# A change to a kernel

A Trainium2 kernel in raw Bass. Each change is traced through the code before it is run; then its result is given, and at the end why.

## The inputs

From the reference program:

~~~python
kernel_name = 'mk_lm_tower_d2_tok_ids512_r4_a0b03f'
~~~

The reference program's inputs, by name, type and shape:

~~~text
x: int32 [4, 512]
itok_BS_0_4999: int32 [4, 512]
fside_BS_numeric_value: float32 [4, 512]
mask_BS_i1_0: int32 [4, 512]
L0_tok_event_table: float32 [5000, 128]
L0_tok_value_table: float32 [1250, 128]
L0_tok_w1: float32 [1, 64]
L0_tok_b1: float32 [64]
L0_tok_w2: float32 [64, 128]
L0_tok_b2: float32 [128]
L0_attn_Wq: float32 [128, 128]
L0_attn_bq: float32 [128]
L0_attn_Wk: float32 [128, 128]
L0_attn_bk: float32 [128]
L0_attn_Wv: float32 [128, 128]
L0_attn_bv: float32 [128]
L0_attn_Wo: float32 [128, 128]
L0_attn_bo: float32 [128]
L0_ffn_Wq: float32 [128, 1024]
L0_ffn_bq: float32 [1024]
L0_ffn_keys: float32 [8, 2, 64, 64]
L0_ffn_w_down: float32 [4096, 128]
L0_ffn_w_up: float32 [4096, 128]
L1_attn_w_q: float32 [128, 512]
L1_attn_w_k: float32 [128, 512]
L1_attn_w_v: float32 [128, 512]
L1_attn_w_out: float32 [512, 128]
L1_attn_b_out: float32 [128]
L1_ffn_gate_weight: float32 [128, 16]
L1_ffn_w1: float32 [16, 128, 128]
L1_ffn_b1: float32 [16, 128]
L1_ffn_w2: float32 [16, 128, 128]
L1_ffn_b2: float32 [16, 128]
~~~

## The kernel

This version passes the check below. Parts that the changes do not touch are left out, as marked.

~~~python
import concourse.bass as bass
from concourse import mybir
from contextlib import ExitStack
def tower(nc, x_idx, val_idx, num_rows, mask_idx, event_table, value_table, tok_w1, tok_b1, tok_w2b2,
          a0_wqkv, a0_bqkv, a0_wo, a0_bo, pk_wqT, pk_bq, pk_keys, pk_down, pk_up,
          a1_wq, a1_wk, a1_wv, a1_wo, a1_bo, moe_gate, moe_w1, moe_b1, moe_w2, moe_b2, out):
    F32, F16, F32R = mybir.dt.float32, mybir.dt.float16, mybir.dt.float32r
    I32, U32, U16 = mybir.dt.int32, mybir.dt.uint32, mybir.dt.uint16
    ALU, ACT, AX = mybir.AluOpType, mybir.ActivationFunctionType, mybir.AxisListType
    ds = bass.ds
    P = 128
    B, S, D = 4, 512, 128
    TPB = S // P
    NT = B * TPB
    EPS = 1e-5
    HD = tok_w1.shape[0]
    H = 8
    UNITS = H * TPB
    DH0 = D // H
    AUG = 32
    HPG = P // AUG
    DH1 = 64
    NK, TOP = 64, 8
    HK = H * TOP
    NU, NV = 128, 32
    HALF = P // 2
    GT = 16
    GP = HALF // GT
    T2 = HALF // 2
    P_UNIT = 1024.0
    NG = NV // 4
    IG = 4
    NE, CAP = 16, S // 16 * 2
    EP = 32
    EMB = (0, 4, 5, 6)
    VD, VP = GP - 1, GP + 1
    LOGITS = (0, 1, 6)
    KEY_BANKS = (1, 2, 3, 0)
    FIRST_QKV = (4, 5, 6, 7)
    DRAIN_QKV = (7, 6, 0, 1)
    EARLY_GATHERS = 13
    KT_EARLY = 4
    GATED = 10
    with ExitStack() as ctx:
        def sb(name, shape, dt=F32):
            return ctx.enter_context(nc.sbuf_tensor(name, shape, dt))
        def sem(name):
            return ctx.enter_context(nc.semaphore(name))
        bank = [ctx.enter_context(nc.psum_tensor(f"bank{i}", [P, 512], F32))[:, :] for i in range(2)]
        quad = ctx.enter_context(nc.psum_tensor("quad", [P, 4, 512], F32))
        bank += [quad[:, i, :] for i in range(4)]
        bank += [ctx.enter_context(nc.psum_tensor(f"bank{i}", [P, 512], F32))[:, :] for i in (6, 7)]
# ... lines 53 to 58 left out
        def h_tile(t):
            return h[:, ds(t * D, D)]
# ... lines 61 to 83 left out
        class Scope:
            def __init__(self):
                self.stack = ExitStack()
            def sb(self, name, shape, dt=F32):
                return self.stack.enter_context(nc.sbuf_tensor(name, shape, dt))
            def close(self):
                self.stack.close()
# ... lines 91 to 123 left out
        HALF_UNITS = UNITS // 2
        R_BANK = (7, 2)
# ... lines 126 to 133 left out
        both = [P, TPB * H // 2, 2, AUG]
# ... lines 135 to 165 left out
        sC.close()
        def half(q):
            return slice(q * UNITS // 2, (q + 1) * UNITS // 2)
        def weigh_args(t, c, k, weights):
            tok = slice(c * GT + k * GT // 2, c * GT + (k + 1) * GT // 2)
            return (vals.rearrange("p v (q t) -> p v q t", q=2)[:, :, :, tok],
                    relu_in_t[:, t % 2].rearrange("p v (q t) -> p v q t", q=2)[:, :, :, tok],
                    weights.rearrange("p (t q v) -> p v q t", q=2, v=NV), ALU.mult)
        def xnT_tile(t):
            return xnT[:, (t % TPB) * P:(t % TPB + 1) * P]
        sD = Scope()
        mD = AttentionMemory("a1", sD, 2)
        oT1 = sD.sb("oT1", [P, H, S])
        wo1 = sD.sb("wo1", [P, H, D])
        wq1 = wd_t[:, 0:512]
        QP = H // 2
        NP1 = QP + H + TPB
        wk1 = wd_t[:, 1024:2048]
        wv1 = wd_t[:, 2048:2560]
        sD.close()
        sE = Scope()
        w1_flat = wu_t[:, 0:NE * P]
        w2_flat = wu_t[:, NE * P:NE * (P + D)]
        w1e = w1_flat.rearrange("p (e f) -> p e f", e=NE)
        w2e = w2_flat.rearrange("p (e f) -> p e f", e=NE)
        xnT_all = sE.sb("xnT_all", [P, B * S])
# ... lines 192 to 212 left out
            def __init__(self, n):
                self.var = sem(n + "_var_ready")
                self.rstd = sem(n + "_rstd_ready")
                self.xn = sem(n + "_xn_ready")
                self.ps = sem(n + "_xnT_in_psum")
                self.sb = sem(n + "_xnT_in_sbuf")
        lnB, lnC, lnD, lnE = LN("lnB"), LN("lnC"), LN("lnD"), LN("lnE")
        class ATT:
            def __init__(self, n, mem, oT, group, scale):
                self.mem, self.oT, self.group, self.scale = mem, oT, group, scale
                self.groups = H // group
# ... lines 224 to 235 left out
        a0, a1 = ATT("a0", mB, oT0, HPG, 1.0), ATT("a1", mD, oT1, 1, DH1 ** -0.5)
# ... lines 237 to 246 left out
        z_rdy, ij_rdy, p_done = sem("z_inverted"), sem("ij_ready"), sem("p_scaled")
        uv_rdy, p_split = sem("uv_ready"), sem("p_split")
        m8_rdy, pair_rdy, b8_rdy, bi_rdy, bab_rdy = sem("first_max"), sem("pair_scores"), sem("pair_max"), sem("pair_index"), sem("pair_position")
        z_sum, z_rec, ext_step, one_v_rdy = sem("z_summed"), sem("z_reciprocal"), sem("one_of_eight_steps"), sem("one_v_ready")
        uvpT_ps, uvpT_sb, onehot = sem("uvpT_in_psum"), sem("uvpT_in_sbuf"), sem("onehot_ready")
        g_ps, g_cp, vals_rdy, vals_pool = sem("g_in_psum"), sem("g_copied"), sem("vals_ready"), sem("vals_by_pool")
        in_ps, relu_rdy = sem("inner_in_psum"), sem("relu_ready")
        ffn_ps, ffn_add = sem("ffn_in_psum"), sem("ffn_added")
        lg_ps, lg_exp_in, lg_exp, aff_rdy = sem("gate_in_psum"), sem("gate_exp_in"), sem("gate_exp"), sem("aff_ready")
        affT_ps, affT_sb, gT_rdy, gN_ps, gN_rdy = sem("affT_in_psum"), sem("affT_in_sbuf"), sem("gT_ready"), sem("gN_in_psum"), sem("gN_ready")
        hid_ps, hid_sb, y_ps, y_add, b2_ps = sem("hid_in_psum"), sem("hid_ready"), sem("y_in_psum"), sem("y_added"), sem("b2_in_psum")
        seq_done = sem("sequence_done")
        y0_sb, ld_wo1 = sem("y0_in_sbuf"), sem("ld_wo1")
        block = ctx.enter_context(nc.Block())
        @block.sync
        def _(sp):
            sp.dma_start(idx_e[:], x_idx).then_inc(ld_idx, 16)
            sp.dma_start(idx_v[:], val_idx).then_inc(ld_idx, 16)
            sp.dma_start(mask_i[:], mask_idx).then_inc(ld_tok, 16)
            sp.dma_start(num_b, num_rows.partition_broadcast(HD)).then_inc(ld_tok, 16)
            sp.dma_start(w1c[:], tok_w1).then_inc(ld_tok, 16)
            sp.dma_start(b1c[:], tok_b1).then_inc(ld_tok, 16)
            sp.dma_start(w2b2[:], tok_w2b2).then_inc(ld_tok, 16)
            sp.dma_start(bo0[:], a0_bo).then_inc(ld_a0, 16)
            sp.dma_start(bo1[:], a1_bo).then_inc(ld_a1, 16)
            sp.dma_start(gate_w[:], moe_gate).then_inc(ld_moe, 16)
            sp.dma_start(b1e[:], moe_b1).then_inc(ld_moe, 16)
            sp.dma_start(bq_s[:], pk_bq).then_inc(ld_pk, 16)
            sp.dma_start(b2e[:], moe_b2).then_inc(ld_moe, 16)
            sp.dma_start(wqkv0[:], a0_wqkv).then_inc(ld_a0, 16)
            sp.dma_start(bqkv0[:], a0_bqkv.partition_broadcast(P)).then_inc(ld_a0, 16)
            sp.dma_start(wo0[:], a0_wo.rearrange("p (g d) -> p g d", g=H // HPG)).then_inc(ld_a0, 16)
            sp.dma_start(wqT_s, pk_wqT.rearrange("p (h d) -> p h d", h=H)).then_inc(ld_pk, 16)
            sp.dma_start(keys_s, pk_keys.rearrange("p (h d) -> p h d", h=H)).then_inc(ld_pk, 16)
            sp.wait_ge(h_ready, B)
            sp.dma_start(wd_t[:], pk_down).then_inc(ld_exp, 16)
            sp.dma_start(wu_t[:], pk_up).then_inc(ld_exp, 16)
            sp.wait_ge(relu_rdy, NT * NV // IG)
            sp.dma_start(wq1, a1_wq).then_inc(ld_a1, 16)
            sp.dma_start(wk1, a1_wk).then_inc(ld_a1, 16)
            sp.dma_start(wv1, a1_wv).then_inc(ld_a1, 16)
            sp.wait_ge(ffn_add, NT)
            sp.dma_start(wo1[:], a1_wo.rearrange("p (h d) -> p h d", h=H)).then_inc(ld_wo1, 16)
            sp.dma_start(w1_flat, moe_w1).then_inc(ld_moe, 16)
            sp.dma_start(w2_flat, moe_w2).then_inc(ld_moe, 16)
            for n, b in enumerate((1, 2, 3, 0)):
                sp.wait_ge(seq_done, n + 1)
                sp.dma_start(out[b].rearrange("(j p) d -> p j d", p=P),
                             h[:, b * S:(b + 1) * S].rearrange("p (j d) -> p j d", j=TPB)).then_inc(out_dma, 16)
            sp.wait_ge(out_dma, 16 * B)
        @block.gpsimd
        def _(pool):
            nc.gpsimd.memset(ident[:], 0.0)
            nc.gpsimd.memset(ones[:], 1.0)
            nc.gpsimd.memset(mhalf[:], -0.5)
# ... lines 302 to 305 left out
            def gather(first, stop):
                for n in range(first, stop):
                    t, (rows, idx, table) = n // 2, ((ev_rows, idx_e, event_table), (vv_rows, idx_v, value_table))[n % 2]
                    nc.gpsimd.indirect_dma_start(
                        out=rows[:, t * D:(t + 1) * D], out_offset=None, in_=table,
                        in_offset=bass.IndirectOffsetOnAxis(ap=idx[:, t:t + 1].bitcast(U32), axis=0)).then_inc(gath[t // TPB], 16)
            pool.wait_ge(ld_idx, 32)
            gather(0, EARLY_GATHERS)
            def rstd_step(ln, i, n):
                pool.wait_ge(ln.var, i + 1)
                nc.gpsimd.tensor_tensor(rstd[:, 0:n], veps[:, 0:n], mhalf[:, 0:n], ALU.pow).then_inc(ln.rstd, 1)
            def spread_sums(b, g):
                pool.wait_ge(a0.rc, 2 * b + g + 1)
                if not (isinstance(b, int) and b == 0 and g == 0):
                    pool.wait_ge(rT_ps, 2 * b + g)
                for_rows = [P, HPG, TPB, AUG]
                nc.gpsimd.tensor_tensor(mB.rspread[:].rearrange("p j a n -> p a j n"),
                                        mB.rrec[:, g * HALF_UNITS:(g + 1) * HALF_UNITS].rearrange("p (a j) -> p a j", j=TPB)
                                        .unsqueeze(3).to_broadcast(for_rows),
                                        ones[:, 0:AUG].unsqueeze(1).unsqueeze(1).to_broadcast(for_rows),
                                        ALU.mult).then_inc(r_spread, 1)
            def normalise(a, b):
                m = a.mem
                for s in range(UNITS):
                    pool.wait_ge(a.rc, b * UNITS + s + 1)
                    if s >= 3:
                        pool.wait_ge(a.tr, b * UNITS + s - 2)
                    nc.gpsimd.tensor_tensor(m.en[:, s % 3, :], m.e[:, s % 3, :],
                                            m.rrec[:, s % 4:s % 4 + 1].to_broadcast([P, S]),
                                            ALU.mult).then_inc(a.nr, 1)
            rstd_step(lnB, 0, TPB)
            gather(EARLY_GATHERS, 2 * NT)
            spread_sums(0, 0)
            with pool.Fori(0, B - 1) as b:
                rstd_step(lnB, b + 1, TPB)
                spread_sums(b, 1)
                spread_sums(b + 1, 0)
            spread_sums(B - 1, 1)
            rstd_step(lnC, 0, TPB)
            nc.gpsimd.iota(iota_u[:], [[1, NU], [0, 2]], base=0, channel_multiplier=0,
                           allow_small_or_imprecise_dtypes=True)
            nc.gpsimd.iota(iota8[:], [[1, TOP], [0, HK]], base=0, channel_multiplier=0,
                           allow_small_or_imprecise_dtypes=True)
# ... lines 349 to 351 left out
            nc.gpsimd.tensor_scalar(iota_v[:], iota_u[:, 0:NV], 0.5, None, ALU.add)
            nc.gpsimd.memset(psp[:], 0.0).then_inc(consts, 1)
            def weigh_second(t):
                for n, (c, k, slot) in enumerate(((0, 0, 2), (0, 1, 0), (1, 1, 1), (2, 1, 0), (3, 1, 1))):
                    pool.wait_ge(g_cp, t * VP + n + 1)
                    if n == 0:
                        pool.wait_ge(relu_rdy, (t + 1) * NG)
                        pool.wait_ge(onehot, (t + 1) * GP)
                    nc.gpsimd.tensor_tensor(*weigh_args(t, c, k, g_sb[:, slot, :])).then_inc(vals_pool, 1)
            def split_p(t):
                both = [P, 2, HK]
                pool.wait_ge(z_rdy, t + 1)
                nc.gpsimd.tensor_tensor(p32[:].rearrange("p (h k) -> p h k", h=H), pe_[:],
                                        pz[:, 2].unsqueeze(2).to_broadcast([P, H, TOP]), ALU.mult).then_inc(p_done, 1)
                pool.drain()
                if t:
                    pool.wait_ge(uvpT_ps, t)
                nc.gpsimd.tensor_copy(uvp[:, 2], p32[:].unsqueeze(1).to_broadcast(both))
                pool.drain()
                nc.gpsimd.tensor_tensor(uvp[:, 3], p32[:].unsqueeze(1).to_broadcast(both), uvp[:, 2],
                                        ALU.subtract).then_inc(p_split, 1)
            def normalise_xn(i):
                if i:
                    pool.wait_ge(lnC.ps, i * TPB)
                pool.drain()
                for j in range(TPB):
                    last = nc.gpsimd.tensor_scalar(xn[:, j, :], h_tile(i * TPB + j), mv[:, j, 0:1], rstd[:, j:j + 1],
                                                   ALU.subtract, ALU.mult)
                last.then_inc(lnC.xn, 1)
            split_p(0)
            split_p(1)
            for t in range(NT):
                weigh_second(t)
                if t % TPB == 0 and t // TPB + 1 < B:
                    rstd_step(lnC, t // TPB + 1, TPB)
                    normalise_xn(t // TPB + 1)
                if t + 2 < NT:
                    split_p(t + 2)
            rstd_step(lnD, 0, TPB)
            with pool.Fori(0, B - 1) as b:
                normalise(a1, b)
                rstd_step(lnD, b + 1, TPB)
            normalise(a1, B - 1)
            with pool.Fori(0, B) as b:
                rstd_step(lnE, b, TPB)
        @block.scalar
        def _(act):
            def copy_xnT(ln, i, n=S, src=None, dst=None):
                act.wait_ge(ln.ps, i + 1)
                nc.scalar.copy(xnT[:, 0:n] if dst is None else dst,
                               bank[7][:, 0:n]).then_inc(ln.sb, 1)
            def copy_rT(b, g):
                act.wait_ge(rT_ps, 2 * b + g + 1)
                nc.scalar.copy(mB.rT[:], bank[R_BANK[g]][:, :]).then_inc(rT_sb, 1)
            def attention(a, b, next_ln=None, n=None, dst=None, tail=None, early_ln=None):
                m = a.mem
                def exp(s):
                    act.wait_ge(a.mx, b * UNITS + s + 1)
                    if s >= 3:
                        act.wait_ge(a.tr if a is a0 else a.nr, b * UNITS + s - 2)
                    sum_at = s if a is a0 else s % 4
                    nc.scalar.activation(m.e[:, s % 3, :], bank[LOGITS[s % 3]][:, :], ACT.Exp,
                                         bias=m.negmax[:, s % 4:s % 4 + 1],
                                         accum_out=m.rowsum[:, sum_at:sum_at + 1]).then_inc(a.ex, 1)
                def expT_hi(s):
                    hd, j = s // TPB, s % TPB
                    act.wait_ge(a.tr, b * UNITS + s + 1)
                    if j == 0 and hd >= 2:
                        act.wait_ge(a.pv, b * UNITS + TPB * (hd - 1))
                    nc.scalar.copy(m.eT[:, hd % 2, 0, :, j * P:(j + 1) * P],
                                   bank[2 + s % 2].rearrange("p (c n) -> p c n", c=TPB)).then_inc(a.hi, 1)
                def outT(g):
                    act.wait_ge(a.pv, b * UNITS + TPB * a.group * (g + 1))
                    nc.scalar.copy(a.oT[:, g, :], bank[4 + g % 2]).then_inc(a.ots, 1)
                for s in range(UNITS + 9):
                    if s < UNITS:
                        exp(s)
                    if 0 <= s - 3 < UNITS:
                        expT_hi(s - 3)
                    done = s - 8
                    if a is not a0 and done > 0 and done % (TPB * a.group) == 0:
                        outT(done // (TPB * a.group) - 1)
                    if a is a0 and s == HALF_UNITS + 5:
                        copy_rT(b, 0)
                    if s == UNITS + 4 and next_ln is not None:
                        copy_xnT(next_ln, b + 1 if n is None else n, dst=dst)
# ... lines 438 to 445 left out
            def copy_kT(b, n):
                act.wait_ge(augT_ps, b * 2 * H + n + 1)
                nc.scalar.copy(mB.kT[:, 0, n, :], bank[n % 4][:, :]).then_inc(augT_act, 1)
            def heads0(b, before=None):
                act.wait_ge(qkv_sb, b * TPB + TPB)
# ... lines 451 to 459 left out
                act.wait_ge(k_aug_rdy, b + 1)
                nc.scalar.copy(k_st[:, half(0), :, 0, :].bitcast(F32R), k_aug[:, half(0)].unsqueeze(2).to_broadcast(both)).then_inc(st_hi, 1)
                act.wait_ge(sig2, b + 1)
                nc.scalar.activation(st0[:, 2], st0[:, 1], ACT.Sqrt).then_inc(sigma, 1)
                nc.scalar.copy(k_st[:, half(1), :, 0, :].bitcast(F32R), k_aug[:, half(1)].unsqueeze(2).to_broadcast(both)).then_inc(st_hi, 1)
                nc.scalar.activation(table_out[:, 1:2], ones[0:1, 0:1], ACT.Exp)
                act.wait_ge(nf, b + 1)
# ... lines 467 to 470 left out
                for q in range(2):
                    nc.scalar.copy(q_st[:, half(q), 0:2, :].bitcast(F32R), q_aug[:, half(q)].unsqueeze(2).to_broadcast(both)).then_inc(st_hi, 1)
                for n in range(KT_EARLY, H):
                    copy_kT(b, n)
# ... lines 475 to 479 left out
                for n in range(0, H, 2):
                    act.wait_ge(augT_ps, b * 2 * H + H + n + 1)
                    nc.scalar.copy(mB.qT[:, n, :], bank[n % 4][:, :]).then_inc(augT_act, 1)
            act.wait_ge(consts, 1)
            copy_xnT(lnB, 0)
            for n in range(2):
                act.wait_ge(kw_ps, n + 1)
                nc.scalar.copy(keyw[:, n * 512:(n + 1) * 512], bank[KEY_BANKS[n]][:, :]).then_inc(kw_sb, 1)
            act.wait_ge(kb_zero, 1)
            for n in range(2):
                act.wait_ge(kw_ps, n + 3)
                nc.scalar.copy(keyb[0:1, n * 512:(n + 1) * 512], bank[KEY_BANKS[2 + n]][0:1, :]).then_inc(kw_sb, 1)
            heads0(0)
            with act.Fori(0, B - 1) as b:
                attention(a0, b, early_ln=lnB)
                heads0(b + 1, b)
            def copy_xnT_tile(t):
                copy_xnT(lnC, t, P, dst=xnT_tile(t))
            def copy_scores(t):
                if t >= 2:
                    act.wait_ge(idx_rdy, t - 1)
                for q in range(2):
                    act.wait_ge(sc_ps, t * 2 + q + 1)
                    nc.scalar.copy(sc[:, t % 2, 4 * q:4 * q + 4].rearrange("p h a n -> p (h a n)"),
                                   bank[q][:, :]).then_inc(sc_sb, 1)
            def relu_inner(t, first, last):
                if first == 0 and t >= 2:
                    act.wait_ge(vals_rdy, (t - 1) * VD)
                    act.wait_ge(vals_pool, (t - 1) * VP)
                for g in range(first, last):
                    act.wait_ge(in_ps, t * NG + g + 1)
                    nc.scalar.activation(relu_in_t[:, t % 2, IG * g:IG * g + IG, :],
                                         bank[g % 2][:, :].rearrange("p (v t) -> p v t", v=IG),
                                         ACT.Relu, scale=1.0 / P_UNIT).then_inc(relu_rdy, 1)
            def expand_indices(t):
                act.wait_ge(idx_rdy, t + 1)
                if t:
                    act.wait_ge(ij_rdy, t)
                for s in range(2):
                    each = i8[:, :, s, :].rearrange("p h a -> p a h").unsqueeze(3).to_broadcast([P, TOP, H, TOP])
                    if s:
                        last = nc.scalar.activation(i8e[:, s], each, ACT.Identity, bias=middle[:, 0:1])
                    else:
                        nc.scalar.mul(i8e[:, s], each, 2.0)
                last.then_inc(i8e_rdy, 1)
            def softmax_exp(t):
                act.wait_ge(best, t + 1)
                nc.scalar.activation(pe_[:], pe_[:], ACT.Exp).then_inc(pexp, 1)
            def copy_uvpT(t):
                act.wait_ge(uvpT_ps, t + 1)
                if t >= 2:
                    act.wait_ge(onehot, (t - 1) * GP)
                for q in range(2):
                    rows = slice(q * HALF, (q + 1) * HALF)
                    src = uvpT16[rows, :, q * HALF:(q + 1) * HALF]
                    nc.scalar.copy(uv[rows, t % 2], src[:, 0:2])
                    last = nc.scalar.copy(psp[rows, t % 2, :, :, q, :].rearrange("p t k a -> p k t a"),
                                          src[:, 2:4].rearrange("p k (t a) -> p k t a", a=2))
                last.then_inc(uvpT_sb, 1)
            def copy_weights(t, first, last):
                for c in range(first, last):
                    act.wait_ge(g_ps, t * GP + c + 1)
                    if c == 0:
                        nc.scalar.copy(g_sb[:, 2, :], quad[:, 0, :]).then_inc(g_cp, 1)
                    if c >= 2:
                        act.wait_ge(vals_pool, t * VP + c)
                    nc.scalar.copy(g_sb[:, c % 2, :], quad[:, 2 * (c % 2) + 1, :]).then_inc(g_cp, 1)
            def first_scores(s):
                if s == UNITS + 4:
                    copy_xnT_tile(0)
                if s == UNITS + 6:
                    copy_scores(0)
# ... lines 552 to 582 left out
            def heads1(b):
                for n in range(NP1):
                    act.wait_ge(p1_ps, b * NP1 + n + 1)
                    src = bank[n % 4][:, :]
                    if n < QP:
                        nc.scalar.mul(mD.qT[0:DH1, 2 * n, :], src[0:DH1, :], a1.scale)
                        nc.scalar.mul(mD.qT[DH1:P, 2 * n + 1, :], src[DH1:P, :], a1.scale).then_inc(p1_hi, 1)
                    elif n < QP + H:
                        nc.scalar.copy(mD.kT[:, 0, n - QP, :], src).then_inc(p1_hi, 1)
                    else:
                        nc.scalar.copy(mD.v[:, n - QP - H, :, 0:DH1],
                                       src.rearrange("p (h d) -> p h d", h=H)).then_inc(p1_hi, 1)
# ... lines 595 to 604 left out
            def gelu(b, e):
                act.wait_ge(hid_ps, b * NE + e + 1)
                if isinstance(b, int) and b == 0 and e < 2:
                    pass
                else:
                    act.wait_ge(y_ps, b * NE + e - 1)
                nc.scalar.activation(hidT[:, e % 2, :], bank[e % 2][:, :], ACT.Gelu_apprx_tanh,
                                     bias=b1e[:, e:e + 1]).then_inc(hid_sb, 1)
            def keep_y0(e):
                act.wait_ge(y_ps, e + 1)
                nc.scalar.copy(y0[:, e, :], bank[2 + e % 2]).then_inc(y0_sb, 1)
            gelu(0, 0)
            act.wait_ge(affT_ps, 1)
            nc.scalar.copy(affT, bank[7][:, :]).then_inc(affT_sb, 1)
            for e in range(1, NE):
                gelu(0, e)
                keep_y0(e - 1)
                if e == GATED + 1:
                    act.wait_ge(gN_ps, 1)
                    nc.scalar.copy(gN, bank[6][:, :]).then_inc(gN_rdy, 1)
            keep_y0(NE - 1)
            with act.Fori(1, B) as b:
# ... lines 627 to 629 left out
        def _(dve):
            V = nc.vector
            def ln_stats(ln, first, n):
                for j in range(n):
                    V.bn_stats(stats[:, j, :], h_tile(first + j))
                dve.drain()
                for j in range(n):
                    V.bn_aggr(mv[:, j, :], stats[:, j, :])
                dve.drain()
                V.tensor_scalar(veps[:, 0:n], mv[:, 0:n, 1], EPS, None, ALU.add).then_inc(ln.var, 1)
            def ln_scale(ln, i, first, n):
                if ln is lnE and i:
                    dve.wait_ge(ln.ps, i)
                dve.wait_ge(ln.rstd, i + 1)
                for j in range(n):
                    last = V.tensor_scalar(xn[:, j, :], h_tile(first + j), mv[:, j, 0:1], rstd[:, j:j + 1],
                                           ALU.subtract, ALU.mult)
                last.then_inc(ln.xn, 1)
            def layer_norm(ln, i, first, n):
                ln_stats(ln, first, n)
                ln_scale(ln, i, first, n)
            def outT0(b, g):
                dve.wait_ge(rT_sb, 2 * b + g + 1)
                dve.wait_ge(a0.pv, b * UNITS + (g + 1) * HALF_UNITS)
                V.tensor_tensor(oT0[:, g, :], bank[4 + g % 2], mB.rT[:], ALU.mult).then_inc(a0.ots, 1)
            def attention(a, b, next_ln=None, n=None, early_ln=None, drained=None):
                m = a.mem
                n = b + 1 if n is None else n
                def rowmax(s):
                    dve.wait_ge(a.qk, b * UNITS + s + 1)
                    V.tensor_reduce(m.negmax[:, s % 4:s % 4 + 1], bank[LOGITS[s % 3]][:, :], AX.X, ALU.max,
                                    negate=True).then_inc(a.mx, 1)
                def invert(s):
                    dve.wait_ge(a.ex, b * UNITS + s + 1)
                    if s >= 4:
                        dve.wait_ge(a.nr, b * UNITS + s - 3)
                    V.reciprocal(m.rrec[:, s % 4:s % 4 + 1], m.rowsum[:, s % 4:s % 4 + 1]).then_inc(a.rc, 1)
                def invert_half(g):
                    dve.wait_ge(a.ex, b * UNITS + (g + 1) * HALF_UNITS)
                    cols = slice(g * HALF_UNITS, (g + 1) * HALF_UNITS)
                    V.reciprocal(m.rrec[:, cols], m.rowsum[:, cols]).then_inc(a.rc, 1)
                def expT_lo(s):
                    hd, j = s // TPB, s % TPB
                    dve.wait_ge(a.hi, b * UNITS + s + 1)
                    part = m.eT[:, hd % 2, :, :, j * P:(j + 1) * P]
                    V.tensor_tensor(part[:, 1], bank[2 + s % 2].rearrange("p (c n) -> p c n", c=TPB),
                                    part[:, 0].bitcast(F32), ALU.subtract).then_inc(a.lo, 1)
# ... lines 677 to 697 left out
            def residual(a, b):
                dve.wait_ge(a.proj, b + 1)
                V.tensor_tensor(h[:, ds(b * S, S)], h[:, ds(b * S, S)], bank[6], ALU.add).then_inc(a.add, 1)
# ... lines 701 to 710 left out
            def embed_numbers(b):
                dve.wait_ge(emb_ps, b + 1)
                V.tensor_tensor(h[:, b * S:(b + 1) * S].rearrange("p (j d) -> p j d", j=TPB),
                                bank[EMB[b]][:, :].rearrange("p (j d) -> p j d", j=TPB),
                                mask_f[:, b * TPB:(b + 1) * TPB].unsqueeze(2).to_broadcast([P, TPB, D]),
                                ALU.mult).then_inc(emb_masked, 1)
            def embed(b):
                span = slice(b * S, (b + 1) * S)
                dve.wait_ge(gath[b], 16 * 2 * TPB)
                V.tensor_tensor(ev_rows[:, span], ev_rows[:, span], vv_rows[:, span], ALU.add)
                dve.drain()
                V.tensor_tensor(h[:, span], h[:, span], ev_rows[:, span], ALU.add).then_inc(h_ready, 1)
                dve.drain()
            def add_bias(b, j, banks):
                dve.wait_ge(qkv_ps, b * TPB + j + 1)
                V.tensor_tensor(qkv0[:, j, :], bank[banks[j]][:, 0:3 * D], bqkv0[:], ALU.add).then_inc(qkv_sb, 1)
            def heads0(b, before=None):
                def wide(s):
                    return st0[:, s].unsqueeze(3).to_broadcast([P, TPB, H, DH0])
# ... lines 730 to 751 left out
                def k_low(q):
                    dve.wait_ge(st_hi, 4 * b + q + 1)
                    V.tensor_tensor(k_st[:, half(q), :, 1, :].bitcast(F32R), k_aug[:, half(q)].unsqueeze(2).to_broadcast(both),
                                    k_st[:, half(q), :, 0, :], ALU.subtract).then_inc(st_lo, 1)
# ... lines 756 to 791 left out
            def keyb_low():
                for n in range(2):
                    dve.wait_ge(kw_sb, n + 3)
                    cols = slice(n * 512, (n + 1) * 512)
                    V.tensor_tensor(keyb[32:33, cols], bank[KEY_BANKS[2 + n]][0:1, :], keyb[0:1, cols].bitcast(F32),
                                    ALU.subtract).then_inc(kb_lo, 1)
# ... lines 798 to 807 left out
            def biases(b):
                def at(s):
                    if s in (UNITS, UNITS + 1):
                        for j in range(2 * (s - UNITS), 2 * (s - UNITS) + 2):
                            add_bias(b, j, DRAIN_QKV)
                return at
# ... lines 814 to 818 left out
            def half_max(t):
                dve.wait_ge(sc_sb, 2 * t + 2)
                for n in range(2 * H):
                    last = V.max(m8[:, n // 2, n % 2, :], sc[:, t % 2, n // 2, n % 2, :])
                last.then_inc(m8_rdy, 1)
            def half_index(t, first, stop):
                if first == 0:
                    dve.wait_ge(m8_rdy, t + 1)
                    if t:
                        dve.wait_ge(i8e_rdy, t)
                for n in range(first, stop):
                    last = V.max_index(i8[:, n // 2, n % 2, :], m8[:, n // 2, n % 2, :], sc[:, t % 2, n // 2, n % 2, :])
                if stop == 2 * H:
                    last.then_inc(idx_rdy, 1)
            def pair_scores():
                V.tensor_tensor(pair_s[:], m8[:, :, 0, :].unsqueeze(3).to_broadcast([P, H, TOP, TOP]),
                                m8[:, :, 1, :].unsqueeze(2).to_broadcast([P, H, TOP, TOP]), ALU.add).then_inc(pair_rdy, 1)
            def pair_max(t):
                dve.wait_ge(pair_rdy, t + 1)
                for n in range(H):
                    last = V.max(b8[:, n, :], pair_s[:, n].rearrange("p a b -> p (a b)"))
                last.then_inc(b8_rdy, 1)
            def pair_index(t):
                dve.wait_ge(b8_rdy, t + 1)
                if t:
                    dve.wait_ge(p_done, t)
                V.tensor_tensor(pe_[:], b8[:], b8[:, :, 0:1].to_broadcast([P, H, TOP]),
                                ALU.subtract).then_inc(best, 1)
                for n in range(H):
                    last = V.max_index(bi[:, n, :], b8[:, n, :], pair_s[:, n].rearrange("p a b -> p (a b)"))
                last.then_inc(bi_rdy, 1)
            def positions(t):
                flat = bi[:].rearrange("p h k -> p (h k)")
                dve.wait_ge(bi_rdy, t + 1)
                V.tensor_scalar(bab[:, 1], flat, TOP - 1, None, ALU.bitwise_and)
                V.tensor_scalar(bab[:, 0], flat, 3, None, ALU.logical_shift_right).then_inc(bab_rdy, 1)
                dve.wait_ge(pexp, t + 1)
                V.tensor_reduce(pz[:, 0], pe_[:], AX.X, ALU.add).then_inc(z_sum, 1)
            def expert_numbers(t):
# ... lines 858 to 874 left out
                for s in range(2):
                    dve.wait_ge(ext_step, steps + 3 + s)
                    V.tensor_tensor(ext[:, s, 0:4], ext[:, s, 0:4], ext[:, s, 4:8], ALU.add).then_inc(ext_step, 1)
                for s in range(2):
                    dve.wait_ge(ext_step, steps + 5 + s)
                    V.tensor_tensor(ext[:, s, 0:2], ext[:, s, 0:2], ext[:, s, 2:4], ALU.add).then_inc(ext_step, 1)
                for s in (1, 0):
                    dve.wait_ge(ext_step, steps + 7 + s)
                    V.tensor_tensor(ij[:, s], ext[:, s, 0], ext[:, s, 1], ALU.add).then_inc(ij_rdy, 1)
                if t:
                    dve.wait_ge(uvpT_ps, t)
# ... lines 886 to 889 left out
                V.scalar_tensor_tensor(uvp[:, 0], ij[:, 1:2].to_broadcast(both), 0.0, ij[:, 0:1].to_broadcast(both),
                                       ALU.is_ge, ALU.add).then_inc(uv_rdy, 1)
            def token_pairs(row, n, values):
                return row.rearrange("p (t a) -> p t a", a=2).unsqueeze(2).to_broadcast([P, n, values, 2])
            def one_v_half(t, q):
                n = T2 // 2
                span = slice(q * n, (q + 1) * n)
                dve.wait_ge(uvpT_sb, t + 1)
                V.tensor_tensor(one_v[:, span], iota_v[:].unsqueeze(1).to_broadcast([P, n, NV, 2]),
                                token_pairs(uv[:, t % 2, 1, q * HALF // 2:(q + 1) * HALF // 2], n, NV),
                                ALU.is_equal).then_inc(one_v_rdy, 1)
            def one_hots(t):
                dve.wait_ge(one_v_rdy, 2 * t + 2)
                V.tensor_tensor(w_v[:].rearrange("p t k q v a -> p t (k q) v a"),
                                one_v[:].unsqueeze(2).to_broadcast([P, T2, 4, NV, 2]),
                                psp[:, t % 2].rearrange("p t k q a -> p t (k q) a").unsqueeze(3).to_broadcast([P, T2, 4, NV, 2]),
                                ALU.mult)
                n = GT // 2
                for c in range(GP):
                    V.tensor_tensor(one_u[:, c * n:(c + 1) * n], iota_u[:].unsqueeze(1).to_broadcast([P, n, NU, 2]),
                                    token_pairs(uv[:, t % 2, 0, c * GT:(c + 1) * GT], n, NU),
                                    ALU.is_equal).then_inc(onehot, 1)
            def weigh(t, c):
                dve.wait_ge(g_ps, t * GP + c + 1)
                if c == 1:
                    dve.wait_ge(relu_rdy, (t + 1) * NG)
                V.tensor_tensor(*weigh_args(t, c, 0, quad[:, 2 * (c % 2), :])).then_inc(vals_rdy, 1)
            def ffn_residual(t):
                dve.wait_ge(ffn_ps, t + 1)
                V.tensor_tensor(h_tile(t), h_tile(t), bank[6][:, 0:D], ALU.add).then_inc(ffn_add, 1)
            dve.wait_ge(consts, 2)
            for t in range(2):
# ... lines 922 to 962 left out
            def heads1(b, before=None):
                for n in range(NP1):
# ... lines 965 to 977 left out
                    else:
                        part = mD.v[:, n - QP - H, :, :]
                        V.tensor_tensor(part[:, :, DH1:P], src.rearrange("p (h d) -> p h d", h=H),
                                        part[:, :, 0:DH1].bitcast(F32), ALU.subtract).then_inc(p1_lo, 1)
            layer_norm(lnD, 0, 0, TPB)
            heads1(0)
# ... lines 984 to 1019 left out
            for b in range(B):
                dve.wait_ge(b2_ps, b + 1)
                V.tensor_tensor(h[:, b * S:(b + 1) * S], h[:, b * S:(b + 1) * S], bank[4 + b % 2],
                                ALU.add).then_inc(y_add, 1)
            dve.drain()
            def add_y0(e):
                for j in range(TPB):
                    last = V.scalar_tensor_tensor(h[:, j * D:(j + 1) * D], y0[:, e, j * D:(j + 1) * D],
                                                  gN[:, j * P + e:j * P + e + 1], h[:, j * D:(j + 1) * D],
                                                  ALU.mult, ALU.add)
                return last
# ... lines 1031 to 1053 left out
        def _(pe):
            mm, tp = nc.tensor.matmul, nc.tensor.transpose
            def transpose_xn(ln, i, n=TPB):
                pe.wait_ge(ln.xn, i + 1)
                for j in range(n):
                    last = tp(bank[7][:, j * P:(j + 1) * P], xn[:, j, :], ident[:])
                last.then_inc(ln.ps, 1)
            def transpose_sums(b, g):
                pe.wait_ge(r_spread, 2 * b + g + 1)
                for j in range(TPB):
                    last = tp(bank[R_BANK[g]][:, j * P:(j + 1) * P], mB.rspread[:, j].rearrange("p a n -> p (a n)"), ident[:])
                last.then_inc(rT_ps, 1)
            def attention(a, b, logits, next_ln=None, n=None, tail=None, early_ln=None, drained=None):
                m = a.mem
                def expT(s):
                    pe.wait_ge(a.ex if a is a0 else a.nr, b * UNITS + s + 1)
                    if s >= 2:
                        pe.wait_ge(a.lo, b * UNITS + s - 1)
                    source = m.e if a is a0 else m.en
                    for c in range(TPB):
                        last = tp(bank[2 + s % 2][:, c * P:(c + 1) * P], source[:, s % 3, c * P:(c + 1) * P], ident[:])
                    last.then_inc(a.tr, 1)
                def pv(s):
                    hd, c = s // TPB, s % TPB
                    g = hd // a.group
                    if c == 0:
                        pe.wait_ge(a.lo, b * UNITS + TPB * (hd + 1))
                    if s % (TPB * a.group) == 0 and g >= 2:
                        pe.wait_ge(a.ots, b * a.groups + g - 1)
                    for part in range(2):
                        last = mm(bank[4 + g % 2], m.v[:, c, hd, :], m.eT[:, hd % 2, part, c, :],
                                  start=(hd % a.group == 0 and c == 0 and part == 0),
                                  stop=(hd % a.group == a.group - 1 and c == TPB - 1 and part == 1))
                    last.then_inc(a.pv, 1)
# ... lines 1088 to 1100 left out
                    if a is a0 and s == UNITS + 4:
                        pe.wait_ge(a.lo, b * UNITS + UNITS - 1)
                        transpose_sums(b, 1)
                    if s == UNITS - 4 and early_ln is not None:
                        if a is a0:
                            pe.wait_ge(rT_sb, 2 * b + 1)
                        transpose_xn(early_ln, b + 1)
                    if s == UNITS + 3 and next_ln is not None:
                        transpose_xn(next_ln, b + 1 if n is None else n)
                    if tail is not None:
                        tail(s)
            def project(a, b, wo, bo, beside=None):
                pe.wait_ge(a.ots, b * a.groups + a.groups)
                for j in range(TPB):
                    dst = bank[6][:, j * D:(j + 1) * D]
                    for g in range(a.groups):
                        mm(dst, a.oT[:, g, j * P:(j + 1) * P], wo(g), start=(g == 0), stop=False)
                    last = mm(dst, ones[0:1, :], bo, start=False, stop=True)
                    if j == TPB - 1:
                        last.then_inc(a.proj, 1)
                    elif beside is not None:
                        beside(j)
            pe.wait_ge(ld_tok, 80)
            pe.wait_ge(tanh_done, B + 1)
            for b in range(B):
                for j in range(TPB):
                    last = mm(bank[EMB[b]][:, j * D:(j + 1) * D], tanhT[:, b * S + j * P:b * S + (j + 1) * P], w2b2[:],
                              start=True, stop=True)
# ... lines 1129 to 1142 left out
            def logits0(s):
                hd, j = s // TPB, s % TPB
                mm(bank[LOGITS[s % 3]][:, :], mB.qT[:, hd, j * P:(j + 1) * P], mB.kT[:, 0, hd, :],
                   start=True, stop=True).then_inc(a0.qk, 1)
            def project0(b):
                project(a0, b, lambda g: wo0[:, g, :], bo0[:])
            def qkv_product(j, banks):
                mm(bank[banks[j]][:, 0:3 * D], xnT[:, j * P:(j + 1) * P], wqkv0[:], start=True, stop=True).then_inc(qkv_ps, 1)
            def qkv_products(b):
                def at(s):
                    if s == UNITS - 1:
                        pe.wait_ge(lnB.sb, b + 2)
                        qkv_product(0, DRAIN_QKV)
                    if s == UNITS:
                        pe.wait_ge(a0.ex, b * UNITS + UNITS - 2)
                        qkv_product(1, DRAIN_QKV)
                    if s == UNITS + 1:
                        for j in (2, 3):
                            pe.wait_ge(a0.ex, b * UNITS + UNITS + j - 3)
                            qkv_product(j, DRAIN_QKV)
                return at
            def heads0(b, before=None):
# ... lines 1165 to 1175 left out
                for n in range(2 * H):
# ... lines 1177 to 1181 left out
                    if n >= 4:
                        if n - 4 < H or n % 2 == 0:
                            pe.wait_ge(augT_act, b * 12 + (n - 3 if n - 4 < H else H + (n - 4 - H) // 2 + 1))
                        else:
                            pe.wait_ge(augT_dve, b * 4 + (n - 4 - H) // 2 + 1)
# ... lines 1187 to 1200 left out
            def transpose_tile(t):
                pe.wait_ge(lnC.xn, t // TPB + 1)
                if t >= 2:
                    pe.wait_ge(uvpT_sb, max(min(t - 1, 2), t - 2))
                tp(bank[7][:, 0:P], xn[:, t % TPB, :], ident[:]).then_inc(lnC.ps, 1)
            def score_products(t, inner_done):
                pe.wait_ge(lnC.sb, t + 1)
                if inner_done:
                    pe.wait_ge(relu_rdy, inner_done * NG)
                elif t:
                    pe.wait_ge(sc_sb, 2 * t)
                for q in range(2):
                    span = slice(q * 512, (q + 1) * 512)
                    mm(bank[q][:, :], xnT_tile(t), keyw[:, span], start=True, stop=False)
                    mm(bank[q][:, :], ones_r[:], keyb[:, span], start=False, stop=True).then_inc(sc_ps, 1)
            def scores(t, inner_done):
                transpose_tile(t)
                score_products(t, inner_done)
            def first_scores(s):
                if s == UNITS + 3:
                    transpose_tile(0)
                if s == UNITS + 5:
                    pe.wait_ge(a0.ex, B * UNITS)
                    score_products(0, 0)
            attention(a0, B - 1, logits0, tail=first_scores)
# ... lines 1226 to 1229 left out
            def transpose_uvp(t):
                pe.wait_ge(uv_rdy, t + 1)
                pe.wait_ge(p_split, t + 1)
                if t:
                    pe.wait_ge(uvpT_sb, t)
                for n in range(4):
                    last = tp(uvpT16[:, n], uvp[:, n].rearrange("p q k -> p (q k)"), ident16[:])
                last.then_inc(uvpT_ps, 1)
            def inner(t, newest):
                for g in range(NG):
                    if newest is not None and g < 2:
                        pe.wait_ge(sc_sb, newest * 2 + g + 1)
                    else:
                        pe.wait_ge(relu_rdy, t * NG + g - 1)
                    for q in range(IG):
                        last = mm(bank[g % 2][:, q * P:(q + 1) * P], wd[:, IG * g + q, :], xnT_tile(t),
                                  start=True, stop=True)
                    last.then_inc(in_ps, 1)
# ... lines 1248 to 1266 left out
            def combine(t):
                pe.wait_ge(vals_rdy, (t + 1) * VD)
                pe.wait_ge(vals_pool, (t + 1) * VP)
                if t:
                    pe.wait_ge(ffn_add, t)
                for v in range(NV):
                    last = mm(bank[6][:, 0:D], vals[:, v, :], wu[:, v, :], start=(v == 0), stop=(v == NV - 1))
                last.then_inc(ffn_ps, 1)
# ... lines 1275 to 1290 left out
            def logits1(s):
                hd, j = s // TPB, s % TPB
                for part in range(2):
                    last = mm(bank[LOGITS[s % 3]][:, :], mD.qT[:, hd, j * P:(j + 1) * P], mD.kT[:, part, hd, :],
                              start=(part == 0), stop=(part == 1))
                last.then_inc(a1.qk, 1)
            def project1(b, beside=None):
                pe.wait_ge(ld_wo1, 16)
                project(a1, b, lambda g: wo1[:, g, :], bo1[:], beside)
            def heads1(b, before=None):
# ... lines 1301 to 1319 left out
            def transpose_early(j):
                if j in (0, 2):
                    b = 1 + j // 2
                    pe.wait_ge(lnE.sb, b)
                    transpose_xn(lnE, b)
            attention(a1, B - 1, logits1, lnE, 0)
            project1(B - 1, transpose_early)
            def gate(b):
                pe.wait_ge(lnE.sb, b + 1)
                for j in range(TPB):
                    last = mm(bank[6][:, (j * B + b) * NE:(j * B + b + 1) * NE],
                              xnT_all[:, b * S + j * P:b * S + (j + 1) * P], gate_w[:], start=True, stop=True)
                last.then_inc(lg_ps, 1)
            pe.wait_ge(ld_moe, 80)
            pe.wait_ge(a1.add, B)
            gate(0)
            gate(1)
            pe.wait_ge(lnE.sb, B - 1)
            transpose_xn(lnE, B - 1)
            gate(2)
            gate(3)
            def up(b, e):
                if not (isinstance(b, int) and b == 0 and e < 2):
                    pe.wait_ge(hid_sb, b * NE + e - 1)
                mm(bank[e % 2][:, :], w1e[:, e, :], xnT_all[:, ds(b * S, S)], start=True, stop=True).then_inc(hid_ps, 1)
            def down(b, e):
                pe.wait_ge(hid_sb, b * NE + e + 1)
                for j in range(TPB):
                    last = mm(bank[2 + e % 2][:, j * D:(j + 1) * D], hidT[:, e % 2, j * P:(j + 1) * P], w2e[:, e, :],
                              start=True, stop=True)
                last.then_inc(y_ps, 1)
            def b2_term(b):
                if b >= 2:
                    pe.wait_ge(y_add, b - 1)
                for j in range(TPB):
                    last = mm(bank[4 + b % 2][:, j * D:(j + 1) * D], gT[b * EP:(b + 1) * EP, j * P:(j + 1) * P],
                              b2e[b * EP:(b + 1) * EP, :], start=True, stop=True)
                last.then_inc(b2_ps, 1)
# ... lines 1358 to 1383 left out
_OUT = ((4, 512, 128), "float32")
def kernel(**inputs):
# ... lines 1386 to 1389 left out
    P, H, NK = 128, 8, 64
    c = np.ascontiguousarray
    def twice(w):
        return c(np.broadcast_to(w.reshape(P, 8, 1, 64), (P, 8, 2, 64))).reshape(P, 1024)
    def by_distance(w):
        w = w.reshape(64, 2, 32, P)
        return c(np.stack([w[:, 0, ::-1], w[:, 1]], 1)).reshape(P, 32, P)
# ... lines 1397 to 1402 left out
    arrays = {
# ... lines 1404 to 1413 left out
        "a0_bqkv": np.concatenate([g["L0_attn_bq"], g["L0_attn_bk"], g["L0_attn_bv"]])[None],
        "a0_wo": c(np.broadcast_to(g["L0_attn_Wo"].reshape(2, 4, 1, 16, P), (2, 4, 2, 16, P))
                   .transpose(1, 2, 3, 0, 4)).reshape(P, 2 * P),
        "a0_bo": g["L0_attn_bo"][None],
        "pk_wqT": c(g["L0_ffn_Wq"].reshape(P, H, P).transpose(2, 1, 0).reshape(P, H * P)),
        "pk_bq": c(g["L0_ffn_bq"].reshape(H, P).T),
        "pk_keys": kbd.reshape(P, H * P),
        "pk_down": c(by_distance(g["L0_ffn_w_down"]).transpose(2, 1, 0)).reshape(P, 4096),
        "pk_up": by_distance(g["L0_ffn_w_up"]).reshape(P, 4096),
        "a1_wq": g["L1_attn_w_q"],
        "a1_wk": twice(g["L1_attn_w_k"]),
        "a1_wv": g["L1_attn_w_v"],
        "a1_wo": c(np.broadcast_to(g["L1_attn_w_out"].reshape(8, 1, 64, P), (8, 2, 64, P))
                   .transpose(1, 2, 0, 3)).reshape(P, 8 * P),
        "a1_bo": g["L1_attn_b_out"][None],
        "moe_gate": g["L1_ffn_gate_weight"],
        "moe_w1": c(g["L1_ffn_w1"].transpose(1, 0, 2).reshape(P, 2048)),
        "moe_b1": c(g["L1_ffn_b1"].T),
        "moe_w2": c(g["L1_ffn_w2"].transpose(1, 0, 2).reshape(P, 2048)),
        "moe_b2": b2.reshape(P, 128),
    }
    nc = bacc.Bacc("TRN2", target_bir_lowering=False, num_devices=1)
    aps = {k: nc.dram_tensor("in_" + k, a.shape, mybir.dt.from_np(a.dtype), kind="ExternalInput").ap()
           for k, a in arrays.items()}
    out = nc.dram_tensor("out_0", _OUT[0], mybir.dt.float32, kind="ExternalOutput").ap()
    tower(nc, *aps.values(), out)
# ... lines 1440 to 1442 left out
~~~

## The check

Each version is built for the chip and then run in the instruction-level simulator with its race detector on. The run must end, and the outputs must be finite and agree with the reference within bounds. A version can fail by a data race, a semaphore race, a deadlock, NaN or inf, wrong values, a read of memory that it has not written, or a refusal by the build. The simulator fills memory that was never written with NaN and refuses most reads of bytes that still belong to an earlier tile. The race detector takes semaphore waits and drains, with what follows from them, as order. Queue order serves between TensorE's matmuls and transposes, except in the row-tile case below; on another engine it does not order a compute instruction's write after an earlier compute instruction's read, whatever the distance. It also counts as data races, when nothing orders them, two engines on one PSUM bank and 32-partition quadrant, reads included; two matmuls from different row tiles of one tiling mode into one bank and quadrant; and two Pool instructions in which different Q7 cores both read or both write the same 16 partitions, the cores being counted from each operand's start partition. A wait on an engine's compute instruction covers its earlier compute instructions. Most reads of SBUF or PSUM bytes last written under another tensor's name are refused, padding included.

## Change 1, to the kernel above

~~~diff
--- before.py
+++ after.py
@@ -175,8 +175,9 @@
             return xnT[:, (t % TPB) * P:(t % TPB + 1) * P]
         sD = Scope()
         mD = AttentionMemory("a1", sD, 2)
-        oT1 = sD.sb("oT1", [P, H, S])
-        wo1 = sD.sb("wo1", [P, H, D])
+        oT1 = sD.sb("oT1", [P, H // 2, S])
+        wo1 = sD.sb("wo1", [P, H // 2, D])
+        o_parts = sD.sb("o_parts", [P, 2, 2, S])
         wq1 = wd_t[:, 0:512]
         QP = H // 2
         NP1 = QP + H + TPB
@@ -256,6 +257,7 @@
         affT_ps, affT_sb, gT_rdy, gN_ps, gN_rdy = sem("affT_in_psum"), sem("affT_in_sbuf"), sem("gT_ready"), sem("gN_in_psum"), sem("gN_ready")
         hid_ps, hid_sb, y_ps, y_add, b2_ps = sem("hid_in_psum"), sem("hid_ready"), sem("y_in_psum"), sem("y_added"), sem("b2_in_psum")
         seq_done = sem("sequence_done")
+        o_added = sem("a1_parts_added")
         y0_sb, ld_wo1 = sem("y0_in_sbuf"), sem("ld_wo1")
         block = ctx.enter_context(nc.Block())
         @block.sync
@@ -286,7 +288,7 @@
             sp.dma_start(wk1, a1_wk).then_inc(ld_a1, 16)
             sp.dma_start(wv1, a1_wv).then_inc(ld_a1, 16)
             sp.wait_ge(ffn_add, NT)
-            sp.dma_start(wo1[:], a1_wo.rearrange("p (h d) -> p h d", h=H)).then_inc(ld_wo1, 16)
+            sp.dma_start(wo1[:], a1_wo.rearrange("p (h d) -> p h d", h=H // 2)).then_inc(ld_wo1, 16)
             sp.dma_start(w1_flat, moe_w1).then_inc(ld_moe, 16)
             sp.dma_start(w2_flat, moe_w2).then_inc(ld_moe, 16)
             for n, b in enumerate((1, 2, 3, 0)):
@@ -324,9 +326,18 @@
                                         .unsqueeze(3).to_broadcast(for_rows),
                                         ones[:, 0:AUG].unsqueeze(1).unsqueeze(1).to_broadcast(for_rows),
                                         ALU.mult).then_inc(r_spread, 1)
+            def add_parts(b, pair):
+                pool.wait_ge(a1.ots, b * H + 2 * pair + 2)
+                nc.gpsimd.tensor_tensor(oT1[:, pair, :], o_parts[:, pair % 2, 0, :], o_parts[:, pair % 2, 1, :],
+                                        ALU.add).then_inc(o_added, 1)
+            def last_parts(b):
+                for pair in range((UNITS - 1 - 10) // (2 * TPB), H // 2):
+                    add_parts(b, pair)
             def normalise(a, b):
                 m = a.mem
                 for s in range(UNITS):
+                    if a is a1 and s >= 10 + 2 * TPB and (s - 10) % (2 * TPB) == 0:
+                        add_parts(b, (s - 10) // (2 * TPB) - 1)
                     pool.wait_ge(a.rc, b * UNITS + s + 1)
                     if s >= 3:
                         pool.wait_ge(a.tr, b * UNITS + s - 2)
@@ -391,8 +402,11 @@
             with pool.Fori(0, B - 1) as b:
                 normalise(a1, b)
                 rstd_step(lnD, b + 1, TPB)
+                last_parts(b)
             normalise(a1, B - 1)
-            with pool.Fori(0, B) as b:
+            rstd_step(lnE, 0, TPB)
+            last_parts(B - 1)
+            for b in range(1, B):
                 rstd_step(lnE, b, TPB)
         @block.scalar
         def _(act):
@@ -422,7 +436,14 @@
                                    bank[2 + s % 2].rearrange("p (c n) -> p c n", c=TPB)).then_inc(a.hi, 1)
                 def outT(g):
                     act.wait_ge(a.pv, b * UNITS + TPB * a.group * (g + 1))
-                    nc.scalar.copy(a.oT[:, g, :], bank[4 + g % 2]).then_inc(a.ots, 1)
+                    if a is a0:
+                        nc.scalar.copy(a.oT[:, g, :], bank[4 + g % 2]).then_inc(a.ots, 1)
+                    else:
+                        if g >= 4 and g % 2 == 0:
+                            act.wait_ge(o_added, b * (H // 2) + g // 2 - 1)
+                        rows = slice(g % 2 * DH1, (g % 2 + 1) * DH1)
+                        nc.scalar.copy(o_parts[rows, g // 2 % 2, 0, :], bank[4 + g % 2][0:DH1, :])
+                        nc.scalar.copy(o_parts[rows, g // 2 % 2, 1, :], bank[4 + g % 2][DH1:P, :]).then_inc(a.ots, 1)
                 for s in range(UNITS + 9):
                     if s < UNITS:
                         exp(s)
@@ -1110,10 +1131,13 @@
                     if tail is not None:
                         tail(s)
             def project(a, b, wo, bo, beside=None):
-                pe.wait_ge(a.ots, b * a.groups + a.groups)
+                if a is a0:
+                    pe.wait_ge(a.ots, b * a.groups + a.groups)
+                else:
+                    pe.wait_ge(o_added, b * (H // 2) + H // 2)
                 for j in range(TPB):
                     dst = bank[6][:, j * D:(j + 1) * D]
-                    for g in range(a.groups):
+                    for g in range(a.groups if a is a0 else H // 2):
                         mm(dst, a.oT[:, g, j * P:(j + 1) * P], wo(g), start=(g == 0), stop=False)
                     last = mm(dst, ones[0:1, :], bo, start=False, stop=True)
                     if j == TPB - 1:
@@ -1423,8 +1447,7 @@
         "a1_wq": g["L1_attn_w_q"],
         "a1_wk": twice(g["L1_attn_w_k"]),
         "a1_wv": g["L1_attn_w_v"],
-        "a1_wo": c(np.broadcast_to(g["L1_attn_w_out"].reshape(8, 1, 64, P), (8, 2, 64, P))
-                   .transpose(1, 2, 0, 3)).reshape(P, 8 * P),
+        "a1_wo": c(g["L1_attn_w_out"].reshape(4, P, P).transpose(1, 0, 2)).reshape(P, 4 * P),
         "a1_bo": g["L1_attn_b_out"][None],
         "moe_gate": g["L1_ffn_gate_weight"],
         "moe_w1": c(g["L1_ffn_w1"].transpose(1, 0, 2).reshape(P, 2048)),
~~~

### Trace

1. The diff, hunk by hunk.
 - sD: `oT1` goes from [P, 8, 512] to [P, 4, 512], `wo1` from [P, 8, 128] to [P, 4, 128], and `o_parts` [P, 2, 2, 512] is added.
 - One semaphore, `o_added`.
 - The DMA into `wo1` is regrouped with h=4.
 - Pool: `add_parts`, `last_parts`, and a call inside `normalise` for a1.
 - Pool order: `last_parts(b)` after `rstd_step(lnD, b + 1)`; `rstd_step(lnE, 0)`, then `last_parts(B - 1)`, then a Python loop for lnE 1 to 3.
 - ScalarE `outT`: for a1, two 64-row copies from bank 4+g%2 into `o_parts`.
 - TensorE `project`: for a1, a wait on `o_added` and four matmuls per tile instead of eight.
 - Host: `a1_wo` becomes [128, 512].

2. Space. Before: oT1 8*512*4 = 16384 bytes plus wo1 4096 = 20480. After: 8192 + 2048 + 8192 = 18432. sD shrinks by 2 KiB, so this adds no space problem.

3. Arithmetic. `mD.v[..., 0:DH1]` holds the high part of V and `DH1:P` the remainder, so a pv bank has the high product in rows 0-63 and the low product in rows 64-127. For g=0, `rows` is 0:64; part 0 takes bank[0:64] and part 1 takes bank[64:128]. For g=1, `rows` is 64:128 with the same two sources. The Pool sum therefore places head 2p in rows 0-63 and head 2p+1 in rows 64-127 of `oT1[:, p]`. The host's reshape(4, 128, 128).transpose(1, 0, 2) gives row r of pair p as w_out row 128p + r, which is head 2p for r<64 and head 2p+1 above. The old code duplicated each head's 64 rows to make the same sum inside the matmul. oT1 and wo1 are both plain F32, so no newly rounded dtype appears. Values agree.

4. Operand legality. The copies read PSUM on ScalarE and write SBUF with fp32, starts 0 and 64, 64 rows, 512 columns. The shift from 0 to 64 changes only each operand's own start partition, which comes from dim 0. The Pool add has three SBUF operands, so Pool touches no PSUM. All start at partition 0 over 128 rows, so each core meets only its own 16 partitions, and neighbouring Pool operations use the same split. Legal.

5. Which pairs are added, and when? `normalise` calls at s=18: (18-10)//8-1 = 0, and at s=26: pair 1. s=34 does not exist. `last_parts` ranges from 21//8 = 2 to 3. Pairs 0,1,2,3 run once each in order, so `o_added` ends a sequence at 4b+4, which `project` awaits.

6. Are the parts written before they are read? Pair 0 waits `a1.ots >= 8b+2`; the second copy of each head increments once, and a wait on it covers the first copy. Pair 3 waits 8b+8. Every row, slot and part is written for both heads, so the add reads no stale or foreign bytes.

7. Are `o_parts` slots overwritten early? g=4 (pair 2, slot 0) waits 4b+1, meaning pair 0 added. g=6 waits 4b+2, meaning pair 1. Odd g follows even g on ScalarE after the same wait. For the next sequence, g=0 and g=2 carry no such wait: does anything order them after pairs 2 and 3 of the last one? `exp(3)` of sequence b+1 waits `a.nr >= 32(b+1)+1`, an increment issued on Pool after `last_parts(b)`. outT(0) runs at s=12, later than s=3. That wait covers Pool's earlier adds; ordered.

8. Is `oT1` overwritten while `project(b)` reads it? add_parts(b+1, 0) waits ots 8(b+1)+2, which ScalarE posts after pv of head 1 of b+1. Attention b+1 takes the matmuls of project(b) as earlier TensorE work, although the loop that places project is left out; matmuls complete in program order. project also runs before the final attention's continuation in the printed last trip. Nothing printed contradicts it.

9. The removed wait: `project` no longer waits on `a.ots`, which also freed banks 4 and 5 for heads 0 and 1 of the next sequence (only g>=2 waits in `pv`). The new wait `o_added >= 4b+4` follows Pool's wait on ots 8b+8, so the release follows transitively, and later uses of banks 4 and 5 by `b2_term` keep it too. Within a sequence g=2 waits 8b+1, posted after both copies of head 0.

10. Deadlock at the in-loop adds. Pool at s=18 has normalised units 0-17 and waits for outT(1). ScalarE issues that at its s=16 (done=8), after exp(16), needing nr 14. pv(4)..pv(7) need lo 8, from units 0-7. The lines fixing TensorE's exact lag are left out, but outT at s-8 places pv(7) near s=15, needing fewer than 18 normalised units. At s=26 outT(3) comes at ScalarE s=24, with exp needing nr 22; pv(15) needs lo 16. The return wait, outT(4) at s=28, needs pair 0, already behind Pool's unit 18; exp(28) itself needs nr 26. outT(6) at s=36 needs pair 1, issued before unit 26. No cycle.

11. Deadlock at the tail. Pool performs `rstd_step(lnD, b+1)` before waiting for ots 8b+6 and 8b+8. outT(7) runs at s=40, after `copy_xnT(next_ln)` at s=36, which needs TensorE's transpose at s=35, which needs xn, which needs rstd. Had last_parts come first, that would circle; the diff places rstd first. Could DVE's statistics wait for project(b)? The loop's call is left out. The final call prints `attention(a1, B - 1, logits1, lnE, 0)` followed by project, so its norm must precede project, and sequence 0's rows do not depend on the last residual. lnD's rows b+1 are likewise different rows.

12. lnE 1 to 3 now queue behind last_parts(B-1). `transpose_early(0)` waits xn for lnE 1 inside project, after project's `o_added` wait. Pair 3 needs outT(7), pv(31) and lo 32. For lnE i=1, `ln_scale` waits `ln.ps >= 1`, from TensorE at s=35; DVE holding back expT_lo(31) behind that would be needed for a cycle. DVE's driver is left out; no printed line places that norm ahead of the final lo work.

13. `wo1` moved to lower bytes. Its DMA still waits `ffn_add >= NT`; combine of the last tile has waited for vals from both DVE and Pool, which closes layer 0's users. `ld_wo1` still counts one DMA, 16. `xnT_all` overlays the front of sD, occupied by the larger `mD`, whose place does not move.

14. `o_added` is incremented only by Pool, in one order, and waited with monotone counts; no semaphore race.

15. Weighing: no fault found. The riskiest access is ScalarE's rewrite of `o_parts` slot 0 at the start of the next sequence; `act.wait_ge(a.tr if a is a0 else a.nr, b * UNITS + s - 2)` closes it. The residual risk is the Pool queue's new blocking against left-out DVE and TensorE lines. The forecast is a pass.

Verdict before the run: it passes the check (chance of passing: 85 in 100).

### Result

The version passed the check. It also gave the right result on a Trainium2 chip.

## Why change 1 passed

A near version failed with a data race:

~~~text
RaceCondition: Serialization hazard (Pool instruction with Q7 core 4 reading SBUF partitions 64-79 then Pool instruction with Q7 core 0 reading SBUF partitions 64-79): the earlier instruction is Pool instruction #224 and engine Pool is only synchronized with Pool instructions through #221 when the current instruction issues; two Q7 cores both reading, or both writing, the same 16 SBUF partitions at the same time can corrupt data and hang the Pool engine (seen on trn2 hardware). Make the Pool engine wait for the earlier instruction's completion before it issues the current one.
Earlier instruction:
[cut]
~~~

From that version to this one (the hunks that bear on the fault; 3 others are left out):

~~~diff
--- before.py
+++ after.py
@@ -178,5 +178,5 @@
         oT1 = sD.sb("oT1", [P, H // 2, S])
         wo1 = sD.sb("wo1", [P, H // 2, D])
-        o_parts = sD.sb("o_parts", [P, 2, S])
+        o_parts = sD.sb("o_parts", [P, 2, 2, S])
         wq1 = wd_t[:, 0:512]
         QP = H // 2
@@ -327,15 +327,16 @@
                                         ones[:, 0:AUG].unsqueeze(1).unsqueeze(1).to_broadcast(for_rows),
                                         ALU.mult).then_inc(r_spread, 1)
-            def add_parts(b, hd):
-                pool.wait_ge(a1.ots, b * H + hd + 1)
-                rows = slice(hd % 2 * DH1, (hd % 2 + 1) * DH1)
-                nc.gpsimd.tensor_tensor(oT1[rows, hd // 2, :], o_parts[rows, 0, :], o_parts[rows, 1, :],
+            def add_parts(b, pair):
+                pool.wait_ge(a1.ots, b * H + 2 * pair + 2)
+                nc.gpsimd.tensor_tensor(oT1[:, pair, :], o_parts[:, pair % 2, 0, :], o_parts[:, pair % 2, 1, :],
                                         ALU.add).then_inc(o_added, 1)
+            def last_parts(b):
+                for pair in range((UNITS - 1 - 10) // (2 * TPB), H // 2):
+                    add_parts(b, pair)
             def normalise(a, b):
                 m = a.mem
                 for s in range(UNITS):
-                    hd = (s - 10) // TPB - 1
-                    if a is a1 and s >= 10 + TPB and (s - 10) % TPB == 0:
-                        add_parts(b, hd)
+                    if a is a1 and s >= 10 + 2 * TPB and (s - 10) % (2 * TPB) == 0:
+                        add_parts(b, (s - 10) // (2 * TPB) - 1)
                     pool.wait_ge(a.rc, b * UNITS + s + 1)
                     if s >= 3:
@@ -439,9 +440,9 @@
                         nc.scalar.copy(a.oT[:, g, :], bank[4 + g % 2]).then_inc(a.ots, 1)
                     else:
-                        if g >= 2:
-                            act.wait_ge(o_added, b * H + g - 1)
+                        if g >= 4 and g % 2 == 0:
+                            act.wait_ge(o_added, b * (H // 2) + g // 2 - 1)
                         rows = slice(g % 2 * DH1, (g % 2 + 1) * DH1)
-                        nc.scalar.copy(o_parts[rows, 0, :], bank[4 + g % 2][0:DH1, :])
-                        nc.scalar.copy(o_parts[rows, 1, :], bank[4 + g % 2][DH1:P, :]).then_inc(a.ots, 1)
+                        nc.scalar.copy(o_parts[rows, g // 2 % 2, 0, :], bank[4 + g % 2][0:DH1, :])
+                        nc.scalar.copy(o_parts[rows, g // 2 % 2, 1, :], bank[4 + g % 2][DH1:P, :]).then_inc(a.ots, 1)
                 for s in range(UNITS + 9):
                     if s < UNITS:
~~~

The easiest place to break was the new add on Pool, which runs between full-width `normalise` instructions. In the near version `add_parts` took one head at a time on `rows = slice(hd % 2 * DH1, (hd % 2 + 1) * DH1)`, so an odd head's operands started at partition 64. Pool cores count from an operand's start partition, so core 0 of that add reads partitions 64-79. In an instruction starting at partition 0, core 4 reads them.

The message reports exactly that: core 4 reading 64-79, then core 0, with Pool synchronized only through #221 when the earlier instruction is #224. The printed part does not name the code lines. By the core numbers the earlier instruction's operand starts at partition 0 and the later one's at 64, and in the printed Pool code only an odd-head add starts at 64; which full-width instruction is #224, perhaps a `normalise` product, is not shown. `pool.wait_ge(a1.ots, ...)` waits on ScalarE and did not cover #224.

This version adds whole pairs: `oT1[:, pair, :], o_parts[:, pair % 2, 0, :], o_parts[:, pair % 2, 1, :]`. Every operand starts at 0 and spans 128 rows, so each core keeps its own 16 partitions. The extra `o_parts` dimension lets ScalarE fill a second pair meanwhile, and `act.wait_ge(o_added, b * (H // 2) + g // 2 - 1)` guards slot reuse. The core-counting rule comes from the message and the check's text.

The trace in hindsight. The forecast was right. Step 4 decided it: "All start at partition 0 over 128 rows, so each core meets only its own 16 partitions". Step 7 closed slot reuse correctly, with waits 4b+1, 4b+2 and `a.nr` at 32(b+1)+1.

Step 8 is false where it says "project also runs before the final attention's continuation in the printed last trip": the printed order is `attention(a1, B - 1, logits1, lnE, 0)` and then `project1(B - 1, transpose_early)`.

Steps 8, 10, 11, 12 and 13 leaned on left-out lines, among them the TensorE lag, the DVE driver and the size of `mD`. The pass settles that the simulator found no cycle or race there.

To carry over. When an add on Pool is split over partition halves beside full-width Pool instructions, check the start partition of each operand: a start at 64 puts core 0 on partitions that core 4 serves in its neighbours, which is a race unless Pool waits for their completion.
